# A change to a kernel

A Trainium2 kernel in Tile. Each change is traced through the code before it is run; then its result is given, and at the end why.

## The inputs

From the reference program:

~~~python
kernel_name = 'mk_seq_postln_d1_jaxref_r4_fa05a4'
~~~

The reference program's inputs, by name, type and shape:

~~~text
L0_attn_x: float32 [8, 1024, 256]
L0_attn_Wq: float32 [256, 256]
L0_attn_bq: float32 [256]
L0_attn_Wk: float32 [256, 256]
L0_attn_bk: float32 [256]
L0_attn_Wv: float32 [256, 256]
L0_attn_bv: float32 [256]
L0_attn_Wo: float32 [256, 256]
L0_attn_bo: float32 [256]
L0_ffn_router_w0: float32 [256, 32]
L0_ffn_wg0: float32 [32, 256, 128]
L0_ffn_wu0: float32 [32, 256, 128]
L0_ffn_wd0: float32 [32, 128, 256]
L0_ffn_router_w1: float32 [256, 32]
L0_ffn_wg1: float32 [32, 256, 128]
L0_ffn_wu1: float32 [32, 256, 128]
L0_ffn_wd1: float32 [32, 128, 256]
~~~

## The kernel

This version passes the check below. Parts that the changes do not touch are left out, as marked.

~~~python
from collections import defaultdict
from contextlib import ExitStack, nullcontext
import numpy as np
import concourse.bass as bass
import concourse.tile as tile
from concourse import mybir
from concourse.bass import ds, ts
from concourse.masks import make_identity
from concourse._compat import with_exitstack
F32 = mybir.dt.float32
BF16 = mybir.dt.bfloat16
I32 = mybir.dt.int32
U32 = mybir.dt.uint32
AF = mybir.ActivationFunctionType
ALU = mybir.AluOpType
AX = mybir.AxisListType
P = 128
B, L, D = 8, 1024, 256
H, DH = 16, 16
E, HID, TOPK = 32, 128, 2
NG = H // 4
NTB = L // P
NT = B * NTB
NU = B * NG
CAP = B * L
BLK = 128
NBLK = B * L * TOPK // BLK + E
NOWHERE = 1 << 22
EPS = 1e-5
SPU = 2 * NTB
SPB = NG * SPU
LEAD = 4
KQ = 96
QPARTS = (0, 1, 2, 0, 1, 0)
KPARTS = (0, 0, 0, 1, 1, 2)
def bc(ap, axis, n):
    ap = ap.unsqueeze(axis)
    shape = list(ap.shape)
    shape[axis] = n
    return ap.to_broadcast(shape)
@with_exitstack
def postln_attn_moe_kernel(ctx: ExitStack, tc: tile.TileContext, x, Wq, bq, Wk, bk, Wv, bv, Wo, bo,
                           rw0, wg0, wu0, wd0, rw1, wg1, wu1, wd1, rope, out):
    nc = tc.nc
    PSUM = bass.MemoryType.PSUM
    const = ctx.enter_context(tc.tile_pool(name="const", bufs=1))
    dram = ctx.enter_context(tc.tile_pool(name="dram", bufs=1, space=bass.MemoryType.DRAM))
    xs = [dram.tile([E * CAP, D], F32, name=f"xs{g}") for g in range(2)]
    md = [dram.tile([E * CAP, 2], F32, name=f"md{g}") for g in range(2)]
    yk = [dram.tile([2 * B * L + NBLK * BLK, D], F32, name=f"yk{g}") for g in range(2)]
    yd = dram.tile([B * L, D], F32, name="yd")
    qd = [dram.tile([H, 6, DH // 2, 2 * L], BF16, name=f"qd{i}") for i in range(2)]
    kd = [dram.tile([H, 6, DH // 2, 2 * L], BF16, name=f"kd{i}") for i in range(2)]
    avd = [dram.tile([H, 32, L], F32, name=f"avd{i}") for i in range(2)]
    rzd = [dram.tile([P, 64], F32, name=f"rzd{i}") for i in range(2)]
    xv = x.rearrange("b l d -> (b l) d").rearrange("(t p) d -> p t d", p=P)
    ydv = yd.rearrange("(t p) d -> p t d", p=P)
    order = tc.keep_in_program_order
    def load(dst, src):
        return order(nc.sync.dma_start(dst, src))
    ident = const.tile([P, P], F32, name="ident")
    make_identity(nc, ident)
    epsc = const.tile([P, 1], F32, name="epsc")
    nc.vector.memset(epsc, EPS)
    iota_e = const.tile([P, E], F32, name="iota_e")
    nc.gpsimd.iota(iota_e, pattern=[[1, E]], base=0, channel_multiplier=0,
                   allow_small_or_imprecise_dtypes=True)
    iota_p = const.tile([P, 1], F32, name="iota_p")
    nc.gpsimd.iota(iota_p, pattern=[[1, 1]], base=0, channel_multiplier=1,
                   allow_small_or_imprecise_dtypes=True)
    count = const.tile([P, 2 * E], F32, name="count")
    nc.vector.memset(count, 0.0)
    attn, after = ExitStack(), ExitStack()
    wpool = attn.enter_context(tc.tile_pool(name="wpool", bufs=1))
    cs = wpool.tile([P, 2, L], F32, name="cs")
    wqT = wpool.tile([P, 2, 2, P], F32, name="wqT")
    wkT = wpool.tile([P, 2, 2, P], F32, name="wkT")
    wvT = wpool.tile([P, 2, D], F32, name="wvT")
    bqc = wpool.tile([P, 2], F32, name="bqc")
    bkc = wpool.tile([P, 2], F32, name="bkc")
    identb = wpool.tile([P, P], BF16, name="identb")
    nc.vector.tensor_copy(identb, ident)
    vt = [wpool.tile([P, NTB, H, DH + 1], F32, name=f"vt{i}") for i in range(2)]
    qs = [wpool.tile([KQ + 3, 4, L], BF16, name=f"qs{i}") for i in range(3)]
    ks = [wpool.tile([KQ + 3, 4, L], BF16, name=f"ks{i}") for i in range(3)]
    def right(name, bufs):
        return after.enter_context(tc.tile_pool(name=name, bufs=bufs, side="right"))
    t1, t2, w4 = right("t1", 1), right("t2", 2), right("w4", 3)
    woT = t1.tile([P, 2, D], F32, name="woT")
    wr = t1.tile([P, 2, 2 * E], F32, name="wr")
    bob = t1.tile([P, D], F32, name="bob")
    zero = t1.tile([P, D], F32, name="zero")
    nowhere = t1.tile([P, E, 2], F32, name="nowhere")
    onesb = t1.tile([P, P], BF16, name="onesb")
    nc.vector.memset(onesb, 1.0)
    before = t1.tile([P, P], BF16, name="before")
    nc.gpsimd.memset(before, 1.0)
    nc.gpsimd.affine_select(out=before, in_=before, compare_op=ALU.is_gt, fill=0.0, base=0,
                            pattern=[[1, P]], channel_multiplier=-1)
    iota_t = t1.tile([P, NT], F32, name="iota_t")
    nc.gpsimd.iota(iota_t, pattern=[[2 * P, NT]], base=0, channel_multiplier=2,
                   allow_small_or_imprecise_dtypes=True)
    iota_k = t1.tile([P, 2], F32, name="iota_k")
    nc.gpsimd.iota(iota_k, pattern=[[1, 2]], base=0, channel_multiplier=0,
                   allow_small_or_imprecise_dtypes=True)
    p2 = after.enter_context(tc.tile_pool(name="p2", bufs=2, space=PSUM))
    p1 = attn.enter_context(tc.tile_pool(name="p1", bufs=3, space=PSUM))
    pa = attn.enter_context(tc.tile_pool(name="pa", bufs=1, space=PSUM))
    w8 = attn.enter_context(tc.tile_pool(name="w8", bufs=4))
    def ps2(name):
        return p2.tile([P, 2, 512], F32, tag="p2", name=name)
    def wide(name):
        return w8.tile([P, 2, L], F32, tag="w8", name=name)
    xin = {}
    def load_x(b):
        xin[b] = w8.tile([P, NTB, D], F32, tag="w8", name=f"xin{b}")
        load(xin[b], xv[:, ts(b, NTB), :])
    av = pa.tile([P, 512], F32, name="av")
    nc.vector.memset(av, 0.0)
    with tc.tile_pool(name="wload", bufs=1) as wl:
        wn = {}
        for name in "kqvo":
            wn[name] = wl.tile([P, 2, D], F32, name=f"w{name}")
# ... lines 124 to 126 left out
        load_x(0)
        for v, dst in ((bk, bkc), (bq, bqc)):
            for a in range(2):
                nc.scalar.dma_start(dst[:, a : a + 1], v.rearrange("(h a i) -> a h i", a=2, i=DH // 2)[a])
        load(cs, rope)
        for name in "vo":
            load(wn[name], w[name].rearrange("(c p) i -> p c i", p=P))
        bvc = wl.tile([P, 2], F32, name="bvc")
        load(bvc, bv.rearrange("(c p) -> p c", p=P))
        bo1 = wl.tile([P, D], F32, name="bo1")
        load(bo1, bo.partition_broadcast(P))
        for g, r in enumerate((rw0, rw1)):
            load(wr[:, :, ts(g, E)], r.rearrange("(c p) e -> p c e", p=P))
        for name, dst in (("k", wkT), ("q", wqT), ("v", wvT), ("o", woT)):
            ps = ps2(f"wT{name}")
            for ic in range(2):
                for oc in range(2):
                    nc.tensor.transpose(ps[:, ic, ts(oc, P)], wn[name][:, oc, ts(ic, P)], ident)
            for ic in range(2):
                if name in "qk":
                    for a in range(2):
                        nc.vector.tensor_copy(
                            dst[:, ic, a, :].rearrange("p (h i) -> p h i", h=H),
                            ps[:, ic, 0:D].rearrange("p (h a i) -> p h a i", a=2, i=DH // 2)[:, :, a, :])
                else:
                    nc.vector.tensor_copy(dst[:, ic, :], ps[:, ic, 0:D])
        bvr = wl.tile([P, 2, P], F32, name="bvr")
        nc.vector.memset(bvr, 1.0)
        for c in range(2):
            nc.vector.tensor_scalar_mul(bvr[:, c, :], bvr[:, c, :], bvc[:, c : c + 1])
        ps = ps2("psbo")
        for c in range(2):
            nc.tensor.matmul(ps[:, 0, 0:D], bvr[:, c, :], woT[:, c, :], start=(c == 0), stop=(c == 1))
        nc.vector.tensor_tensor(bob, bo1, ps[:, 0, 0:D], ALU.add)
    for i in range(3):
        nc.gpsimd.memset(ks[i][KQ : KQ + 3, :, :], 1.0)
    for v in vt:
        nc.gpsimd.memset(v[:, :, :, DH:], 1.0)
    nc.gpsimd.memset(zero, 0.0)
    nc.gpsimd.memset(nowhere[:, :, 0], float(NOWHERE))
    nc.gpsimd.memset(nowhere[:, :, 1], 0.0)
    a1 = attn.enter_context(tc.tile_pool(name="a1", bufs=1))
    a2 = attn.enter_context(tc.tile_pool(name="a2", bufs=2))
    a3 = attn.enter_context(tc.tile_pool(name="a3", bufs=3))
    ptp = attn.enter_context(tc.tile_pool(name="ptp", bufs=4))
    def zeros(g, q):
        def first(a):
            return a.rearrange("(e n) d -> n e d", e=E)[0:P]
        load(first(xs[g])[:, ts(q, 8), :], bc(zero, 1, 8))
        if q == 0:
            load(first(md[g]), nowhere)
    xT, raw, tmp = {}, {}, {}
    def make_xT(b, half):
        if half == 0:
            xT[b] = wide(f"xT{b}")
        ps = ps2(f"psx{b}_{half}")
        for t in range(4):
            for ic in range(2):
                nc.tensor.transpose(ps[:, ic, ts(t, P)], xin[b][:, half * 4 + t, ts(ic, P)], ident)
        nc.scalar.copy(xT[b][:, :, ts(half, 512)], ps)
    def project_qk(b, op, half):
        if half == 0:
            raw[b, op] = wide(f"raw{b}_{op}")
        ps = ps2(f"psqk{b}_{op}_{half}")
        w, bias = ((wqT, bqc), (wkT, bkc))[op]
        for a in range(2):
            for ic in range(2):
                nc.tensor.matmul(ps[:, a, :], w[:, ic, a, :], xT[b][:, ic, ts(half, 512)],
                                 start=(ic == 0), stop=(ic == 1))
        for a in range(2):
            nc.scalar.activation(raw[b, op][:, a, ts(half, 512)], ps[:, a, :], AF.Identity,
                                 bias=bias[:, a : a + 1])
    def rotate(b, op, eng):
        r = raw.pop((b, op))
        t = wide(f"rt{b}_{op}")
        cos, sin = cs[:, 0, :], cs[:, 1, :]
        for a in range(2):
            eng.tensor_tensor(t[:, a, :], r[:, a, :], sin, ALU.mult)
        for a in range(2):
            eng.tensor_tensor(r[:, a, :], r[:, a, :], cos, ALU.mult)
        eng.tensor_tensor(r[:, 0, :], r[:, 0, :], t[:, 1, :], ALU.subtract)
        eng.tensor_tensor(r[:, 1, :], r[:, 1, :], t[:, 0, :], ALU.add)
        h, m, l = raw[b, op] = [ptp.tile([P, 2, L], BF16, tag="pt", name=f"pt{b}_{op}_{i}") for i in range(3)]
        eng.tensor_copy(h, r)
        eng.tensor_tensor(r, r, h, ALU.subtract)
        eng.tensor_copy(m, r)
        eng.tensor_tensor(l, r, m, ALU.subtract)
    def store_parts(b, op, heads):
        pt = raw[b, op]
        dst, parts = ((qd, QPARTS), (kd, KPARTS))[op]
        rows = ds(heads.start * 8, len(heads) * 8)
        for i in sorted(range(6), key=lambda i: parts[i]):
            load(dst[b % 2][heads.start : heads.stop, i], pt[parts[i]][rows].rearrange("p a t -> p (a t)"))
    def load_stack(u, op):
        b, g = divmod(u, NG)
        src, dst = ((qd, qs), (kd, ks))[op]
        load(dst[u % 3][0:KQ], src[b % 2][ts(g, 4)].rearrange("h b i (a t) -> (b i a) h t", a=2))
    def project_v(b, half):
        ps = ps2(f"psv{b}_{half}")
        v4 = ps.rearrange("p a (c d) -> p (a c) d", d=D)
        for t in range(4):
            for ic in range(2):
                nc.tensor.matmul(v4[:, t, :], xT[b][:, ic, ts(half * 4 + t, P)], wvT[:, ic, :],
                                 start=(ic == 0), stop=(ic == 1))
        nc.scalar.copy(vt[b % 2][:, ts(half, 4), :, 0:DH], v4.rearrange("p t (h i) -> p t h i", h=H))
    negm, negp = {}, {}
    def max_tile(m):
        v, k = divmod(m, 2 * NTB)
        u, half = divmod(v, 2)
        t, j = divmod(k, 4)
        if k == 0:
            negm[v] = a2.tile([P, NTB // 2, 4], F32, tag="negm", name=f"negm{v}")
        ps = ps2(f"psm{v}_{k}")
        for c in range(2):
            nc.tensor.matmul(ps[:, c, :], qs[u % 3][0:KQ, j, ds(half * 512 + t * P, P)],
                             ks[u % 3][0:KQ, j, ts(c, 512)], start=True, stop=True)
        nc.vector.tensor_reduce(negm[v][:, t, j : j + 1], ps.rearrange("p a n -> p (a n)"), AX.X,
                                ALU.max, negate=True)
    def max_split(v):
        n = negm.pop(v)
        negp[v] = pt = a2.tile([P, NTB // 2, 3, 4], BF16, tag="negp", name=f"negp{v}")
        nc.vector.tensor_copy(pt[:, :, 0, :], n)
        nc.vector.tensor_tensor(n, n, pt[:, :, 0, :], ALU.subtract)
        nc.vector.tensor_copy(pt[:, :, 1, :], n)
        nc.vector.tensor_tensor(pt[:, :, 2, :], n, pt[:, :, 1, :], ALU.subtract)
    def max_turn(v):
        u, half = divmod(v, 2)
        pt = negp.pop(v)
        ps = p2.tile([P, L], BF16, tag="p2", name=f"psn{v}")
        for t in range(NTB // 2):
            nc.tensor.transpose(ps[0:12, ts(t, P)], pt[:, t].rearrange("p s j -> p (s j)"), identb)
        nm = a2.tile([12, 512], BF16, tag="nm", name=f"nm{v}")
        nc.scalar.copy(nm, ps[0:12, 0:512])
        load(qs[u % 3][KQ : KQ + 3, :, ts(half, 512)], nm)
    es = {}
    def score(u, s, j):
        half, c = divmod(s, NTB)
        if j == 0:
            es[u, s] = a3.tile([P, 4, 512], F32, tag="es", name=f"es{u}_{s}")
        ps = p1.tile([P, 512], F32, tag="p1", name=f"pss{u}_{s}_{j}")
        nc.tensor.matmul(ps, ks[u % 3][:, j, ts(c, P)], qs[u % 3][:, j, ts(half, 512)],
                         start=True, stop=True)
        nc.scalar.activation(es[u, s][:, j, :], ps, AF.Exp, scale=DH ** -0.5)
    def values(u, s):
        half, c = divmod(s, NTB)
        b, g = divmod(u, NG)
        e = es.pop((u, s))
        for j in range(4):
            nc.tensor.matmul(av[ds(32 * j, DH + 1), :], vt[b % 2][:, c, 4 * g + j, :], e[:, j, :],
                             start=(c == 0), stop=(c == NTB - 1))
        if c == NTB - 1:
            ev = a2.tile([P, 512], F32, tag="ev", name=f"ev{u}_{half}")
            nc.scalar.copy(ev, av)
            load(avd[b % 2][ts(g, 4), :, ts(half, 512)], ev)
    def layernorm_stats(pool, rows, n, name):
        st = pool.tile([P, n, 6], F32, tag="bst", name=f"bst{name}")
        mv = pool.tile([P, n, 2], F32, tag="mv", name=f"mv{name}")
        for i in range(n):
            nc.vector.bn_stats(st[:, i, :], rows[:, i, :])
            nc.vector.bn_aggr(mv[:, i, :], st[:, i, :])
        nc.scalar.activation(mv[:, :, 1], mv[:, :, 1], AF.Sqrt, bias=epsc)
        nc.vector.reciprocal(mv[:, :, 1], mv[:, :, 1])
        return mv
    NH = NTB // 2
    S = 2 * NH
    class Tail:
        def __init__(self, b, half):
            self.b, self.half = b, half
            self.nm = f"{b}_{half}"
            self.tiles = ds(b * NTB + half * NH, NH)
            self.slots = ts(half, S)
        def load_rows(self):
            self.rows = t2.tile([P, NH, D], F32, tag="rows", name=f"rows{self.nm}")
            load(self.rows, xv[:, self.tiles, :])
        def add_bo(self):
            nc.gpsimd.tensor_tensor(self.rows, self.rows, bc(bob, 1, NH), ALU.add)
        def sums(self):
            src = avd[self.b % 2][:, :, ts(self.half, 512)]
            self.z = t1.tile([P, 64], F32, tag="z", name=f"z{self.nm}")
            load(self.z, src[:, DH, :].rearrange("h (t n) -> h t n", n=64))
            self.at = w4.tile([P, 2, 512], F32, tag="w4", name=f"at{self.nm}")
            for c in range(2):
                load(self.at[:, c, :], src[ts(c, 8), 0:DH, :])
        def inverse(self):
            rz = rzd[self.half]
            nc.vector.reciprocal(self.z, self.z)
            load(rz, self.z)
            self.rz = w4.tile([P, 2, 512], F32, tag="w4", name=f"rz{self.nm}")
            for c in range(2):
                load(self.rz[:, c, :], bc(rz.rearrange("(h t) n -> h (t n)", h=H)[ts(c, 8)], 1, DH))
        def scale(self):
            nc.vector.tensor_tensor(self.at, self.at, self.rz, ALU.mult)
        def out_proj(self, t):
            ps = ps2(f"pso{self.nm}_{t}")
            for i in range(2):
                for c in range(2):
                    nc.tensor.matmul(ps[:, i, 0:D], self.at[:, c, ts(t + i, P)], woT[:, c, :],
                                     start=(c == 0), stop=(c == 1))
            r = self.rows[:, t : t + 2, :]
            nc.vector.tensor_tensor(r, ps[:, :, 0:D], r, ALU.add)
        def stats(self):
            self.mv = layernorm_stats(t2, self.rows, NH, f"a{self.nm}")
        def norm(self):
            for i in range(NH):
                nc.vector.tensor_scalar(self.rows[:, i, :], self.rows[:, i, :], self.mv[:, i, 0:1],
                                        self.mv[:, i, 1:2], op0=ALU.subtract, op1=ALU.mult)
        def keep(self):
            load(ydv[:, self.tiles, :], self.rows)
        def logits(self):
            ps = ps2(f"pst{self.nm}")
            for t in range(NH):
                for ic in range(2):
                    nc.tensor.transpose(ps[:, ic, ts(t, P)], self.rows[:, t, ts(ic, P)], ident)
            self.yT = yT = w4.tile([P, 2, 512], F32, tag="w4", name=f"yT{self.nm}")
            nc.scalar.copy(yT, ps)
        def logits_b(self):
            self.lg = t1.tile([P, NH, 2 * E], F32, tag="lg", name=f"lg{self.nm}")
            pl = ps2(f"psl{self.nm}")
            for t in range(NH):
                for ic in range(2):
                    nc.tensor.matmul(pl[:, 0, ts(t, 2 * E)], self.yT[:, ic, ts(t, P)], wr[:, ic, :],
                                     start=(ic == 0), stop=(ic == 1))
            nc.scalar.copy(self.lg.rearrange("p t e -> p (t e)"), pl[:, 0, 0 : NH * 2 * E])
        def softmax(self):
            lg = self.lg.rearrange("p t (g e) -> p (t g) e", g=2)
            m = t1.tile([P, S], F32, tag="rm", name=f"rm{self.nm}")
            nc.vector.tensor_reduce(m, lg, AX.X, ALU.max)
            nc.vector.tensor_tensor(lg, lg, bc(m, 2, E), ALU.subtract)
            nc.scalar.activation(lg, lg, AF.Exp)
            nc.vector.tensor_reduce(m, lg, AX.X, ALU.add)
            nc.vector.reciprocal(m, m)
            nc.vector.tensor_tensor(lg, lg, bc(m, 2, E), ALU.mult)
        def top(self):
            self.m8 = t1.tile([P, S, 8], F32, tag="m8", name=f"m8{self.nm}")
            self.i8 = t1.tile([P, S, 8], U32, tag="i8", name=f"i8{self.nm}")
            lg = self.lg.rearrange("p t (g e) -> p (t g) e", g=2)
            for s in range(S):
                nc.vector.max(self.m8[:, s, :], lg[:, s, :])
                nc.vector.max_index(self.i8[:, s, :], self.m8[:, s, :], lg[:, s, :])
        def chosen(self):
            i8 = self.i8[:, :, 0:2].rearrange("p (t g) k -> p t g k", g=2)
            m8 = self.m8[:, :, 0:2].rearrange("p (t g) k -> p t g k", g=2)
            self.ix = ix = t1.tile([P, NH, 2, 2], F32, tag="ix", name=f"ix{self.nm}")
            nc.vector.tensor_copy(ix, i8)
            self.mt = mt = t2.tile([P, NH, 2, 2, 2], F32, tag="mt", name=f"mt{self.nm}")
# ... lines 372 to 375 left out
            self.oh = oh = t1.tile([P, NH, 2, 2, E], F32, tag="oh", name=f"oh{self.nm}")
# ... lines 377 to 379 left out
        def ranks_a(self):
            oh = self.oh.rearrange("p t g k e -> p (t g) k e")
            self.c = c = t1.tile([P, NH, 2 * E], BF16, tag="rc", name=f"rc{self.nm}")
            self.cum = cum = t1.tile([P, NH + 1, 2 * E], BF16, tag="rcum", name=f"rcum{self.nm}")
            nc.vector.tensor_tensor(c.rearrange("p t (g e) -> p (t g) e", g=2), oh[:, :, 0, :], oh[:, :, 1, :],
                                    ALU.add)
            nc.vector.memset(cum[:, 0, :], 0.0)
            for t in range(NH):
                nc.vector.tensor_tensor(cum[:, t + 1, :], cum[:, t, :], c[:, t, :], ALU.add)
        def ranks_b(self):
# ... lines 390 to 397 left out
            r = t1.tile([P, NH, 2 * E], F32, tag="rr", name=f"rr{self.nm}")
# ... lines 399 to 403 left out
            rk = t1.tile([P, NH * 4], F32, tag="rk", name=f"rk{self.nm}")
            nc.vector.tensor_reduce(rk, oh.rearrange("p t g k e -> p (t g k) e"), AX.X, ALU.add)
            self.spos = t2.tile([P, NH * 4], I32, tag="spos", name=f"spos{self.nm}")
            nc.vector.scalar_tensor_tensor(self.spos, self.ix.rearrange("p t g k -> p (t g k)"), float(CAP),
                                           rk, op0=ALU.mult, op1=ALU.add)
        def scatter(self, t, g, dst, src, name):
            for k in range(2):
                s = (t * 2 + g) * 2 + k
                sca = order(nc.gpsimd.indirect_dma_start(
                    out=dst[g][:, :],
                    out_offset=bass.IndirectOffsetOnAxis(ap=self.spos[:, s : s + 1], axis=0),
                    in_=src(k), in_offset=None))
                tc.declare_no_dep(sca.ins, group=f"{name}{g}", reason="each row has a slot of its own")
                tc.add_to_no_dep_group(f"{name}{g}", sca.ins)
        def scatter_rows(self, t, g):
            self.scatter(t, g, xs, lambda k: self.rows[:, t, :], "rows")
        def scatter_meta(self, t, g):
            self.scatter(t, g, md, lambda k: self.mt[:, t, g, k, :], "meta")
        def tasks(self):
# ... lines 423 to 426 left out
            yield 4, self.scale
            yield 5, lambda: self.out_proj(0)
            yield 7, lambda: self.out_proj(2)
            yield 9, self.stats
            yield 10, self.norm
# ... lines 432 to 439 left out
            for g in range(2):
                wait = 8 * g + (1000 * g if self.b == B - 1 else 0)
                for t in range(NH):
                    yield 22 + 2 * t + wait, lambda t=t, g=g: self.scatter_rows(t, g)
                for t in range(NH):
                    yield 39 + 2 * t + wait, lambda t=t, g=g: self.scatter_meta(t, g)
    todo = defaultdict(list)
    def at(step, task):
        todo[step].append(task)
    for b in range(1, B):
        s0 = SPB * (b - 1) - 8
        at(s0 - 4, lambda b=b: load_x(b))
        for half in range(2):
            at(s0 + half, lambda b=b, h=half: make_xT(b, h))
            for op in range(2):
                at(s0 + 2 + 4 * op + 2 * half, lambda b=b, o=op, h=half: project_qk(b, o, h))
            at(SPB * (b - 1) + 2 + 2 * half, lambda b=b, h=half: project_v(b, h))
        for op in range(2):
            at(s0 + 6 + 6 * op, lambda b=b, o=op: rotate(b, o, nc.gpsimd))
            at(s0 + 20 + 14 * op, lambda b=b, o=op: store_parts(b, o, range(H)))
    for u in range(2, NU):
        for op in range(2):
            at(SPU * (u - 2), lambda u=u, o=op: load_stack(u, o))
    for v in range(2 * NU):
        at(NTB * v - LEAD, lambda v=v: max_split(v))
        at(NTB * v - LEAD + 1, lambda v=v: max_turn(v))
    for b in range(B):
        for half in range(2):
            for s, task in Tail(b, half).tasks():
                at(SPB * (b + 1) - NTB * (1 - half) + 1 + s, task)
    def run(step):
        for task in todo.pop(step, []):
            task()
    for half in range(2):
        make_xT(0, half)
    for op in (1, 0):
        for half in range(2):
            project_qk(0, op, half)
    for op in (1, 0):
        rotate(0, op, nc.vector)
        store_parts(0, op, range(4))
        load_stack(0, op)
        store_parts(0, op, range(4, H))
    for op in (1, 0):
        load_stack(1, op)
    for half in range(2):
        project_v(0, half)
    for i in range(8):
        g, q = divmod(i, 4)
        at(8 * i, lambda g=g, q=q: zeros(g, q))
    NS = SPU * NU
    for step in range(-NTB - LEAD, NS + 1):
        m = 2 * (step + NTB + LEAD)
        more = m < 4 * NTB * NU
        u, s = divmod(step, SPU)
        live = 0 <= step < NS
        if live:
            score(u, s, 0)
# ... lines 498 to 503 left out
        if more:
            max_tile(m + 1)
        if step >= 1:
            values(*divmod(step - 1, SPU))
        run(step)
    attn.close()
    weights = ((wg0, wu0, wd0), (wg1, wu1, wd1))
    def load_experts(pool, g):
        wgu = pool.tile([P, E, 2, 2, HID], F32, name=f"wgu{g}")
        wdn = pool.tile([P, E, D], F32, name=f"wdn{g}")
        def part(q, i):
            es = ts(q, 2)
            if i == 2:
                load(wdn[:, es, :], weights[g][2][es].rearrange("e p f -> p e f"))
            else:
                load(wgu[:, es, i].rearrange("p e j f -> p e (j f)"),
                     weights[g][i][es].rearrange("e (p j) f -> p e (j f)", j=2))
        return (wgu, wdn), [lambda q=q, i=i: part(q, i) for q in range(E // 2) for i in range(3)]
    kp = ctx.enter_context(tc.tile_pool(name="kp", bufs=1))
    far = kp.tile([P, 1], F32, name="far")
    nc.vector.memset(far, float(NOWHERE))
    m2 = ctx.enter_context(tc.tile_pool(name="m2", bufs=2))
    m3 = ctx.enter_context(tc.tile_pool(name="m3", bufs=3))
    m4 = ctx.enter_context(tc.tile_pool(name="m4", bufs=4))
    m8 = ctx.enter_context(tc.tile_pool(name="m8", bufs=9))
    ex0, dpx = ExitStack(), ExitStack()
    wts = [None, None]
    wts[0], parts = load_experts(ex0.enter_context(tc.tile_pool(name="we0", bufs=1)), 0)
    dp = dpx.enter_context(tc.tile_pool(name="dp", bufs=1))
    d2 = dpx.enter_context(tc.tile_pool(name="d2", bufs=2))
    for i, part in enumerate(parts):
        at(NS + 5 + i // 4, part)
    for step in sorted(todo):
        run(step)
    def small(shape, name, dt=F32):
        return dp.tile(shape, dt, name=name)
    def keep(shape, name, dt=F32):
        return kp.tile(shape, dt, name=name)
# ... lines 542 to 547 left out
    ends, step = nb, 1
# ... lines 549 to 552 left out
        ends, step = nxt, 2 * step
# ... lines 554 to 557 left out
    NC = -(-NBLK // P)
    blk = small([P, 3, 2, NC], "blk")
    for g in range(2):
        for c in range(NC):
            o = d2.tile([P, E], F32, tag="bo", name=f"bo{g}_{c}")
            o2 = d2.tile([P, E], F32, tag="bo2", name=f"bo2{g}_{c}")
            v = d2.tile([P, 4], F32, tag="bv", name=f"bv{g}_{c}")
# ... lines 565 to 576 left out
            nc.vector.tensor_tensor(v[:, 3:4], v[:, 0:1], v[:, 2:3], ALU.min)
            nc.vector.tensor_tensor(ov, v[:, 0:1], v[:, 3:4], ALU.subtract)
            nc.vector.scalar_tensor_tensor(r0, e, float(CAP), v[:, 3:4], op0=ALU.mult, op1=ALU.add)
    sel = small([P, 2, P], "sel")
# ... lines 581 to 586 left out
    for i in range(3):
        diag = d2.tile([P, 2 * NC, P], F32, tag="diag", name=f"diag{i}")
        for c in range(2 * NC):
            nc.vector.tensor_scalar_mul(diag[:, c, :], ident,
                                        blk[:, i].rearrange("p g c -> p (g c)")[:, c : c + 1])
        dst, lhs = (tab, sel[:, i, :]) if i < 2 else (pso, ones)
        nc.tensor.matmul(dst[:, 0 : 2 * NC * P], lhs, diag.rearrange("p i n -> p (i n)"), start=(i != 1),
                         stop=(i != 0))
    def rows_of(ps):
        return ps[:, 0 : 2 * NC * P].rearrange("p (g n) -> p g n", g=2)[:, :, 0:NBLK]
    br = keep([2, 2, NBLK], "br", I32)
    nc.vector.tensor_copy(br, rows_of(tab)[0:2])
    sh = keep([P, 2, NBLK], "sh", BF16)
    nc.vector.tensor_copy(sh, rows_of(pso))
    dpx.close()
    after.close()
    px = ctx.enter_context(tc.tile_pool(name="px", bufs=2, space=PSUM))
    pg = ctx.enter_context(tc.tile_pool(name="pg", bufs=2, space=PSUM))
    ph = ctx.enter_context(tc.tile_pool(name="ph", bufs=2, space=PSUM))
    py = ctx.enter_context(tc.tile_pool(name="py", bufs=2, space=PSUM))
    st, expert, row0 = {}, {}, {}
    xload = []
    AHEAD = 4
    def registers(engine, what, g, n, top, into, after):
        with tc.issue_after(after) if after is not None else nullcontext():
            _, v = nc.values_load_multi_w_load_instructions(
                br[what : what + 1, g, n : n + AHEAD], engines=[engine], min_val=0, max_val=top,
                skip_runtime_bounds_check_because="the table holds no others")
        for i in range(AHEAD):
            into[g, n + i] = v[i]
    def fetch(g, n):
        if n % AHEAD == 0:
            registers(mybir.EngineType.SP, 1, g, n, E * CAP - BLK, row0, xload[-1] if xload else None)
        r0 = row0.pop((g, n))
        xb = m4.tile([P, D], F32, tag="xb", name=f"xb{g}_{n}")
        load(xb, xs[g][ds(r0, BLK), :])
        mb = m8.tile([P, 2], F32, tag="mb", name=f"mb{g}_{n}")
        xload.append(load(mb, md[g][ds(r0, BLK), :]).ins)
        st[g, n] = [xb, mb]
    def turn(g, n):
        xb = st[g, n][0]
        ps = px.tile([P, 2, BLK], F32, tag="px", name=f"px{g}_{n}")
        for j in range(2):
            order(nc.tensor.transpose(ps[:, j, :], xb[:, j:D:2], ident))
        xbT = m3.tile([P, 2, BLK], F32, tag="xbT", name=f"xbT{g}_{n}")
        order(nc.vector.tensor_copy(xbT, ps))
        st[g, n].append(xbT)
    def up(g, n):
        xbT = st[g, n][2]
        wgu, _ = wts[g]
# ... lines 637 to 639 left out
        pgu = pg.tile([P, 512], F32, tag="pg", name=f"pgu{g}_{n}")
# ... lines 641 to 646 left out
        h = m2.tile([P, HID], F32, tag="h", name=f"h{g}_{n}")
# ... lines 648 to 650 left out
        at = m2.tile([P, 1], F32, tag="at", name=f"at{g}_{n}")
        order(nc.vector.scalar_tensor_tensor(at, iota_p, sh[:, g, n : n + 1], far, op0=ALU.is_lt, op1=ALU.mult))
        order(nc.vector.tensor_tensor(at, at, mb[:, 0:1], ALU.add))
        to = m8.tile([P, 1], I32, tag="to", name=f"to{g}_{n}")
        order(nc.vector.scalar_tensor_tensor(to, iota_p, float(2 * B * L + n * BLK), at, op0=ALU.add, op1=ALU.min))
        st[g, n] += [h, to]
    def turn_h(g, n):
        h = st[g, n][3]
        ps = ph.tile([P, BLK], F32, tag="ph", name=f"ph{g}_{n}")
        order(nc.tensor.transpose(ps, h, ident))
        hT = m2.tile([P, BLK], F32, tag="hT", name=f"hT{g}_{n}")
        order(nc.scalar.copy(hT, ps))
        st[g, n].append(hT)
    def down(g, n):
        _, mb, _, _, to, hT = st.pop((g, n))
        e = expert.pop((g, n))
        wdn = wts[g][1]
        pyt = py.tile([P, D], F32, tag="py", name=f"py{g}_{n}")
        order(nc.tensor.matmul(pyt, hT, wdn[:, ds(e, 1), :].rearrange("p e f -> p (e f)"), start=True,
                                    stop=True))
        yb = m3.tile([P, D], F32, tag="yb", name=f"yb{g}_{n}")
# ... lines 672 to 677 left out
    def group(g, between):
        for n in range(NBLK + 7):
            for lag, stage in ((0, fetch), (5, up), (3, turn), (6, turn_h), (7, down)):
                if 0 <= n - lag < NBLK:
                    stage(g, n - lag)
            between(n)
    wts[1], parts = load_experts(ctx.enter_context(tc.tile_pool(name="we1", bufs=1, side="right")), 1)
    def between(n):
        if n % 3 == 2 and n < 3 * len(parts):
            parts[n // 3]()
    group(0, between)
    ex0.close()
    fp = ctx.enter_context(tc.tile_pool(name="fp", bufs=1))
    f3 = ctx.enter_context(tc.tile_pool(name="f3", bufs=6))
    f4 = ctx.enter_context(tc.tile_pool(name="f4", bufs=4))
    acc = fp.tile([P, NT, D], F32, name="acc")
    ov = out.rearrange("b l d -> (b l) d").rearrange("(t p) d -> p t d", p=P)
    part = {}
    def rows_in(g, ct, i):
        if g == 0:
            load(acc[:, ts(i, ct), :], ydv[:, ts(i, ct), :])
        r = part[g, i] = f3.tile([P, 2, 2, D], F32, tag="r", name=f"r{g}_{i}")
        load(r[:, 0:ct].rearrange("p t k d -> p t (k d)"),
             yk[g][0 : 2 * B * L].rearrange("(t p k) d -> p t (k d)", p=P, k=2)[:, ts(i, ct), :])
    def pair(g, ct, i):
        r = part[g, i]
        nc.gpsimd.tensor_tensor(r[:, 0:ct, 0, :], r[:, 0:ct, 0, :], r[:, 0:ct, 1, :], ALU.add)
    def add(g, ct, i):
        rows = acc[:, ts(i, ct), :]
        nc.vector.tensor_tensor(rows, rows, part.pop((g, i))[:, 0:ct, 0, :], ALU.add)
    def between(n):
        ct, every = 2, 4
        i, k = divmod(n - 1, every)
        for when, lag, task in ((0, 0, rows_in), (1, 1, pair), (2, 2, add)):
            if k == when and 0 <= i - lag < NT // ct:
                task(0, ct, i - lag)
    group(1, between)
    CT = 2
    NF = NT // CT
# ... lines 717 to 719 left out
    for i in range(NF):
# ... lines 721 to 724 left out
        rows = acc[:, ts(i, CT), :]
        mv = layernorm_stats(f4, rows, CT, f"f{i}")
        nb = f4.tile([P, CT], F32, tag="nb", name=f"nbf{i}")
# ... lines 728 to 736 left out
def rope_table():
    inv = np.float32(1.0) / np.float32(10000.0) ** (np.arange(0, DH, 2, dtype=np.float32) / np.float32(DH))
    freqs = np.outer(inv, np.arange(L, dtype=np.float32))
    rows = np.stack([np.cos(freqs), np.sin(freqs)], axis=1).astype(np.float32)
    return np.ascontiguousarray(np.tile(rows, (H, 1, 1)))
_INS = ["L0_attn_x", "L0_attn_Wq", "L0_attn_bq", "L0_attn_Wk", "L0_attn_bk", "L0_attn_Wv", "L0_attn_bv",
        "L0_attn_Wo", "L0_attn_bo", "L0_ffn_router_w0", "L0_ffn_wg0", "L0_ffn_wu0", "L0_ffn_wd0",
        "L0_ffn_router_w1", "L0_ffn_wg1", "L0_ffn_wu1", "L0_ffn_wd1"]
def kernel(**inputs):
# ... lines 746 to 750 left out
    args = [nc.dram_tensor(name, a.shape, mybir.dt.from_np(a.dtype), kind="ExternalInput").ap()
            for name, a in arrays.items()]
    args.append(nc.dram_tensor("out_0_dram", (B, L, D), F32, kind="ExternalOutput").ap())
# ... lines 754 to 758 left out
~~~

## The check

Each version is built for the chip and then run in the instruction-level simulator with its race detector on. The run must end, and the outputs must be finite and agree with the reference within bounds. A version can fail by a data race, a semaphore race, a deadlock, NaN or inf, wrong values, a read of memory that it has not written, or a refusal by the build. The simulator fills memory that was never written with NaN and refuses most reads of bytes that still belong to an earlier tile. Tile gives a tile its slot at its first write; tiles of one tag take their slots in the order in which the code first writes them, while other ready work may be reordered; a deadlock over slots is found when the kernel is built. The race detector takes semaphore waits and drains, with what follows from them, as order. Queue order serves between TensorE's matmuls and transposes, except in the row-tile case below; on another engine it does not order a compute instruction's write after an earlier compute instruction's read, whatever the distance. It also counts as data races, when nothing orders them, two engines on one PSUM bank and 32-partition quadrant, reads included; two matmuls from different row tiles of one tiling mode into one bank and quadrant; and two Pool instructions in which different Q7 cores both read or both write the same 16 partitions, the cores being counted from each operand's start partition. A wait on an engine's compute instruction covers its earlier compute instructions. Most reads of SBUF or PSUM bytes last written under another tensor's name are refused, padding included.

## Change 1, to the kernel above

~~~diff
--- before.py
+++ after.py
@@ -8,6 +8,7 @@
 from concourse.masks import make_identity
 from concourse._compat import with_exitstack
 F32 = mybir.dt.float32
+F32R = mybir.dt.float32r
 BF16 = mybir.dt.bfloat16
 I32 = mybir.dt.int32
 U32 = mybir.dt.uint32
@@ -49,8 +50,8 @@
     md = [dram.tile([E * CAP, 2], F32, name=f"md{g}") for g in range(2)]
     yk = [dram.tile([2 * B * L + NBLK * BLK, D], F32, name=f"yk{g}") for g in range(2)]
     yd = dram.tile([B * L, D], F32, name="yd")
-    qd = [dram.tile([H, 6, DH // 2, 2 * L], BF16, name=f"qd{i}") for i in range(2)]
-    kd = [dram.tile([H, 6, DH // 2, 2 * L], BF16, name=f"kd{i}") for i in range(2)]
+    qd = [dram.tile([H, 2, 6, DH // 2, L], BF16, name=f"qd{i}") for i in range(2)]
+    kd = [dram.tile([H, 2, 6, DH // 2, L], BF16, name=f"kd{i}") for i in range(2)]
     avd = [dram.tile([H, 32, L], F32, name=f"avd{i}") for i in range(2)]
     rzd = [dram.tile([P, 64], F32, name=f"rzd{i}") for i in range(2)]
     xv = x.rearrange("b l d -> (b l) d").rearrange("(t p) d -> p t d", p=P)
@@ -70,27 +71,37 @@
                    allow_small_or_imprecise_dtypes=True)
     count = const.tile([P, 2 * E], F32, name="count")
     nc.vector.memset(count, 0.0)
-    attn, after = ExitStack(), ExitStack()
-    wpool = attn.enter_context(tc.tile_pool(name="wpool", bufs=1))
+    make, attn, after, rest = (ExitStack() for _ in range(4))
+    def pool(stack, name, bufs, side="left", **kw):
+        return stack.enter_context(tc.tile_pool(name=name, bufs=bufs, side=side, **kw))
+    t2 = pool(rest, "t2", 2, "right")
+    t1, w4 = pool(after, "t1", 1, "right"), pool(after, "w4", 4, "right")
+    a1, a2, a3 = (pool(attn, f"a{i}", i, "right") for i in (1, 2, 3))
+    qs, ks, vt, free = [None] * 3, [None] * 3, [None] * 2, {}
+    def ring(stack, i):
+        r = pool(stack, f"ring{i}", 1, "right")
+        qs[i], ks[i] = (r.tile([KQ + 3, 4, L], BF16, name=f"{n}{i}") for n in ("qs", "ks"))
+    def values_of(stack, i):
+        vt[i] = pool(stack, f"vt{i}", 1, "right").tile([P, NTB, H, DH + 1], F32, name=f"vt{i}")
+    ring(attn, (NU - 1) % 3)
+    values_of(attn, (B - 1) % 2)
+    for step, what, i in ((SPU * (NU - 1), ring, (NU - 2) % 3), (SPU * (NU - 2), ring, (NU - 3) % 3),
+                          (SPB * (B - 1), values_of, B % 2)):
+        free[step] = ExitStack()
+        what(free[step], i)
+    wpool = pool(make, "wpool", 1)
     cs = wpool.tile([P, 2, L], F32, name="cs")
-    wqT = wpool.tile([P, 2, 2, P], F32, name="wqT")
-    wkT = wpool.tile([P, 2, 2, P], F32, name="wkT")
-    wvT = wpool.tile([P, 2, D], F32, name="wvT")
+    wqT, wkT = ([wpool.tile([P, 2, 2, P], F32R, name=f"w{n}T{i}") for i in range(2)] for n in "qk")
+    wvT = [wpool.tile([P, 2, D], F32R, name=f"wvT{i}") for i in range(2)]
     bqc = wpool.tile([P, 2], F32, name="bqc")
     bkc = wpool.tile([P, 2], F32, name="bkc")
-    identb = wpool.tile([P, P], BF16, name="identb")
+    zero = wpool.tile([P, D], F32, name="zero")
+    nowhere = wpool.tile([P, E, 2], F32, name="nowhere")
+    identb = a1.tile([P, P], BF16, name="identb")
     nc.vector.tensor_copy(identb, ident)
-    vt = [wpool.tile([P, NTB, H, DH + 1], F32, name=f"vt{i}") for i in range(2)]
-    qs = [wpool.tile([KQ + 3, 4, L], BF16, name=f"qs{i}") for i in range(3)]
-    ks = [wpool.tile([KQ + 3, 4, L], BF16, name=f"ks{i}") for i in range(3)]
-    def right(name, bufs):
-        return after.enter_context(tc.tile_pool(name=name, bufs=bufs, side="right"))
-    t1, t2, w4 = right("t1", 1), right("t2", 2), right("w4", 3)
-    woT = t1.tile([P, 2, D], F32, name="woT")
+    woT = [t1.tile([P, 2, D], F32R, name=f"woT{i}") for i in range(2)]
     wr = t1.tile([P, 2, 2 * E], F32, name="wr")
     bob = t1.tile([P, D], F32, name="bob")
-    zero = t1.tile([P, D], F32, name="zero")
-    nowhere = t1.tile([P, E, 2], F32, name="nowhere")
     onesb = t1.tile([P, P], BF16, name="onesb")
     nc.vector.memset(onesb, 1.0)
     before = t1.tile([P, P], BF16, name="before")
@@ -103,18 +114,21 @@
     iota_k = t1.tile([P, 2], F32, name="iota_k")
     nc.gpsimd.iota(iota_k, pattern=[[1, 2]], base=0, channel_multiplier=0,
                    allow_small_or_imprecise_dtypes=True)
-    p2 = after.enter_context(tc.tile_pool(name="p2", bufs=2, space=PSUM))
-    p1 = attn.enter_context(tc.tile_pool(name="p1", bufs=3, space=PSUM))
-    pa = attn.enter_context(tc.tile_pool(name="pa", bufs=1, space=PSUM))
-    w8 = attn.enter_context(tc.tile_pool(name="w8", bufs=4))
+    p2 = pool(after, "p2", 2, space=PSUM)
+    p1 = pool(attn, "p1", 3, space=PSUM)
+    pa = pool(attn, "pa", 1, space=PSUM)
+    w4k = pool(make, "w4k", 2)
+    xp = pool(make, "xp", 1)
+    rp = pool(make, "rp", 3)
     def ps2(name):
         return p2.tile([P, 2, 512], F32, tag="p2", name=name)
-    def wide(name):
-        return w8.tile([P, 2, L], F32, tag="w8", name=name)
     xin = {}
-    def load_x(b):
-        xin[b] = w8.tile([P, NTB, D], F32, tag="w8", name=f"xin{b}")
-        load(xin[b], xv[:, ts(b, NTB), :])
+    def load_x(b, half):
+        xin[b, half] = w4k.tile([P, 4, D], F32, tag="xin", name=f"xin{b}_{half}")
+        load(xin[b, half], xv[:, ds(b * NTB + half * 4, 4), :])
+    def split(hi, lo, src):
+        nc.scalar.copy(hi, src)
+        nc.vector.tensor_tensor(lo, src, hi, ALU.subtract)
     av = pa.tile([P, 512], F32, name="av")
     nc.vector.memset(av, 0.0)
     with tc.tile_pool(name="wload", bufs=1) as wl:
@@ -124,7 +138,8 @@
         w = {"q": Wq, "k": Wk, "v": Wv, "o": Wo}
         for name in "kq":
             nc.scalar.dma_start(wn[name], w[name].rearrange("(c p) i -> p c i", p=P))
-        load_x(0)
+        for half in range(2):
+            load_x(0, half)
         for v, dst in ((bk, bkc), (bq, bqc)):
             for a in range(2):
                 nc.scalar.dma_start(dst[:, a : a + 1], v.rearrange("(h a i) -> a h i", a=2, i=DH // 2)[a])
@@ -133,6 +148,7 @@
             load(wn[name], w[name].rearrange("(c p) i -> p c i", p=P))
         bvc = wl.tile([P, 2], F32, name="bvc")
         load(bvc, bv.rearrange("(c p) -> p c", p=P))
+        wof = wl.tile([P, 2, D], F32, name="wof")
         bo1 = wl.tile([P, D], F32, name="bo1")
         load(bo1, bo.partition_broadcast(P))
         for g, r in enumerate((rw0, rw1)):
@@ -145,18 +161,19 @@
             for ic in range(2):
                 if name in "qk":
                     for a in range(2):
-                        nc.vector.tensor_copy(
-                            dst[:, ic, a, :].rearrange("p (h i) -> p h i", h=H),
-                            ps[:, ic, 0:D].rearrange("p (h a i) -> p h a i", a=2, i=DH // 2)[:, :, a, :])
+                        split(*(w[:, ic, a, :].rearrange("p (h i) -> p h i", h=H) for w in dst),
+                              ps[:, ic, 0:D].rearrange("p (h a i) -> p h a i", a=2, i=DH // 2)[:, :, a, :])
                 else:
-                    nc.vector.tensor_copy(dst[:, ic, :], ps[:, ic, 0:D])
+                    split(dst[0][:, ic, :], dst[1][:, ic, :], ps[:, ic, 0:D])
+                    if name == "o":
+                        nc.scalar.copy(wof[:, ic, :], ps[:, ic, 0:D])
         bvr = wl.tile([P, 2, P], F32, name="bvr")
         nc.vector.memset(bvr, 1.0)
         for c in range(2):
             nc.vector.tensor_scalar_mul(bvr[:, c, :], bvr[:, c, :], bvc[:, c : c + 1])
         ps = ps2("psbo")
         for c in range(2):
-            nc.tensor.matmul(ps[:, 0, 0:D], bvr[:, c, :], woT[:, c, :], start=(c == 0), stop=(c == 1))
+            nc.tensor.matmul(ps[:, 0, 0:D], bvr[:, c, :], wof[:, c, :], start=(c == 0), stop=(c == 1))
         nc.vector.tensor_tensor(bob, bo1, ps[:, 0, 0:D], ALU.add)
     for i in range(3):
         nc.gpsimd.memset(ks[i][KQ : KQ + 3, :, :], 1.0)
@@ -165,69 +182,69 @@
     nc.gpsimd.memset(zero, 0.0)
     nc.gpsimd.memset(nowhere[:, :, 0], float(NOWHERE))
     nc.gpsimd.memset(nowhere[:, :, 1], 0.0)
-    a1 = attn.enter_context(tc.tile_pool(name="a1", bufs=1))
-    a2 = attn.enter_context(tc.tile_pool(name="a2", bufs=2))
-    a3 = attn.enter_context(tc.tile_pool(name="a3", bufs=3))
-    ptp = attn.enter_context(tc.tile_pool(name="ptp", bufs=4))
+    ptp = pool(make, "ptp", 6)
     def zeros(g, q):
         def first(a):
             return a.rearrange("(e n) d -> n e d", e=E)[0:P]
         load(first(xs[g])[:, ts(q, 8), :], bc(zero, 1, 8))
         if q == 0:
             load(first(md[g]), nowhere)
-    xT, raw, tmp = {}, {}, {}
+    xT, raw, pt = {}, {}, {}
     def make_xT(b, half):
-        if half == 0:
-            xT[b] = wide(f"xT{b}")
         ps = ps2(f"psx{b}_{half}")
+        x = xin.pop((b, half))
         for t in range(4):
             for ic in range(2):
-                nc.tensor.transpose(ps[:, ic, ts(t, P)], xin[b][:, half * 4 + t, ts(ic, P)], ident)
-        nc.scalar.copy(xT[b][:, :, ts(half, 512)], ps)
+                nc.tensor.transpose(ps[:, ic, ts(t, P)], x[:, t, ts(ic, P)], ident)
+        xT[b, half] = [xp.tile([P, 2, 512], F32R, tag=f"xT{i}", name=f"xT{b}_{half}_{i}") for i in range(2)]
+        split(*xT[b, half], ps)
+    def products(out, lhs, rhs):
+        steps = [(i, j, c) for i, j in ((0, 0), (0, 1), (1, 0)) for c in range(2)]
+        for i, j, c in steps:
+            nc.tensor.matmul(out, lhs(i, c), rhs(j, c), start=(i, j, c) == steps[0], stop=(i, j, c) == steps[-1])
     def project_qk(b, op, half):
-        if half == 0:
-            raw[b, op] = wide(f"raw{b}_{op}")
+        x = xT[b, half]
         ps = ps2(f"psqk{b}_{op}_{half}")
         w, bias = ((wqT, bqc), (wkT, bkc))[op]
+        raw[b, op, half] = r = rp.tile([P, 2, 512], F32, tag="raw", name=f"raw{b}_{op}_{half}")
         for a in range(2):
-            for ic in range(2):
-                nc.tensor.matmul(ps[:, a, :], w[:, ic, a, :], xT[b][:, ic, ts(half, 512)],
-                                 start=(ic == 0), stop=(ic == 1))
+            products(ps[:, a, :], lambda i, c: w[i][:, c, a, :], lambda j, c: x[j][:, c, :])
         for a in range(2):
-            nc.scalar.activation(raw[b, op][:, a, ts(half, 512)], ps[:, a, :], AF.Identity,
-                                 bias=bias[:, a : a + 1])
-    def rotate(b, op, eng):
-        r = raw.pop((b, op))
-        t = wide(f"rt{b}_{op}")
-        cos, sin = cs[:, 0, :], cs[:, 1, :]
+            nc.scalar.activation(r[:, a, :], ps[:, a, :], AF.Identity, bias=bias[:, a : a + 1])
+    def rotate(b, op, half, eng):
+        r = raw.pop((b, op, half))
+        t = w4k.tile([P, 2, 512], F32, tag="rt", name=f"rt{b}_{op}_{half}")
+        cos, sin = (cs[:, i, ts(half, 512)] for i in range(2))
         for a in range(2):
             eng.tensor_tensor(t[:, a, :], r[:, a, :], sin, ALU.mult)
         for a in range(2):
             eng.tensor_tensor(r[:, a, :], r[:, a, :], cos, ALU.mult)
         eng.tensor_tensor(r[:, 0, :], r[:, 0, :], t[:, 1, :], ALU.subtract)
         eng.tensor_tensor(r[:, 1, :], r[:, 1, :], t[:, 0, :], ALU.add)
-        h, m, l = raw[b, op] = [ptp.tile([P, 2, L], BF16, tag="pt", name=f"pt{b}_{op}_{i}") for i in range(3)]
-        eng.tensor_copy(h, r)
+        h, m, l = pt[b, op, half] = [ptp.tile([P, 2, 512], BF16, tag="pt", name=f"pt{b}_{op}_{half}_{i}")
+                                     for i in range(3)]
+        copy = nc.scalar.copy if eng is nc.vector else eng.tensor_copy
+        copy(h, r)
         eng.tensor_tensor(r, r, h, ALU.subtract)
-        eng.tensor_copy(m, r)
+        copy(m, r)
         eng.tensor_tensor(l, r, m, ALU.subtract)
-    def store_parts(b, op, heads):
-        pt = raw[b, op]
+    def store_parts(b, op, half, heads=range(H)):
+        src = pt[b, op, half]
         dst, parts = ((qd, QPARTS), (kd, KPARTS))[op]
         rows = ds(heads.start * 8, len(heads) * 8)
         for i in sorted(range(6), key=lambda i: parts[i]):
-            load(dst[b % 2][heads.start : heads.stop, i], pt[parts[i]][rows].rearrange("p a t -> p (a t)"))
-    def load_stack(u, op):
+            load(dst[b % 2][heads.start : heads.stop, half, i], src[parts[i]][rows].rearrange("p a t -> p (a t)"))
+    def load_stack(u, op, half):
         b, g = divmod(u, NG)
         src, dst = ((qd, qs), (kd, ks))[op]
-        load(dst[u % 3][0:KQ], src[b % 2][ts(g, 4)].rearrange("h b i (a t) -> (b i a) h t", a=2))
+        load(dst[u % 3][0:KQ, :, ts(half, 512)],
+             src[b % 2][ts(g, 4), half].rearrange("h b i (a t) -> (b i a) h t", a=2))
     def project_v(b, half):
         ps = ps2(f"psv{b}_{half}")
         v4 = ps.rearrange("p a (c d) -> p (a c) d", d=D)
+        x = xT.pop((b, half))
         for t in range(4):
-            for ic in range(2):
-                nc.tensor.matmul(v4[:, t, :], xT[b][:, ic, ts(half * 4 + t, P)], wvT[:, ic, :],
-                                 start=(ic == 0), stop=(ic == 1))
+            products(v4[:, t, :], lambda i, c: x[i][:, c, ts(t, P)], lambda j, c: wvT[j][:, c, :])
         nc.scalar.copy(vt[b % 2][:, ts(half, 4), :, 0:DH], v4.rearrange("p t (h i) -> p t h i", h=H))
     negm, negp = {}, {}
     def max_tile(m):
@@ -316,12 +333,12 @@
                 load(self.rz[:, c, :], bc(rz.rearrange("(h t) n -> h (t n)", h=H)[ts(c, 8)], 1, DH))
         def scale(self):
             nc.vector.tensor_tensor(self.at, self.at, self.rz, ALU.mult)
+            self.a = [w4.tile([P, 2, 512], F32R, tag="w4", name=f"a{i}{self.nm}") for i in range(2)]
+            split(*self.a, self.at)
         def out_proj(self, t):
             ps = ps2(f"pso{self.nm}_{t}")
-            for i in range(2):
-                for c in range(2):
-                    nc.tensor.matmul(ps[:, i, 0:D], self.at[:, c, ts(t + i, P)], woT[:, c, :],
-                                     start=(c == 0), stop=(c == 1))
+            for k in range(2):
+                products(ps[:, k, 0:D], lambda i, c: self.a[i][:, c, ts(t + k, P)], lambda j, c: woT[j][:, c, :])
             r = self.rows[:, t : t + 2, :]
             nc.vector.tensor_tensor(r, ps[:, :, 0:D], r, ALU.add)
         def stats(self):
@@ -447,19 +464,23 @@
     def at(step, task):
         todo[step].append(task)
     for b in range(1, B):
-        s0 = SPB * (b - 1) - 8
-        at(s0 - 4, lambda b=b: load_x(b))
+        s0 = SPB * (b - 1) if b > 1 else -NTB - LEAD
         for half in range(2):
-            at(s0 + half, lambda b=b, h=half: make_xT(b, h))
-            for op in range(2):
-                at(s0 + 2 + 4 * op + 2 * half, lambda b=b, o=op, h=half: project_qk(b, o, h))
-            at(SPB * (b - 1) + 2 + 2 * half, lambda b=b, h=half: project_v(b, h))
-        for op in range(2):
-            at(s0 + 6 + 6 * op, lambda b=b, o=op: rotate(b, o, nc.gpsimd))
-            at(s0 + 20 + 14 * op, lambda b=b, o=op: store_parts(b, o, range(H)))
+            at(s0 - 4 + half, lambda b=b, h=half: load_x(b, h))
+            s = s0 + 7 * half
+            at(s, lambda b=b, h=half: make_xT(b, h))
+            for op in (1, 0):
+                at(s + 3 - 2 * op, lambda b=b, o=op, h=half: project_qk(b, o, h))
+                at(s + 3 - 2 * op, lambda b=b, o=op, h=half: rotate(b, o, h, nc.gpsimd))
+                at(s0 + 12 + 8 * half + 4 * (1 - op), lambda b=b, o=op, h=half: store_parts(b, o, h))
+            at(s + 5, lambda b=b, h=half: project_v(b, h))
+    for step, stack in free.items():
+        at(step, stack.close)
+    at(SPB * (B - 2) + 40, make.close)
     for u in range(2, NU):
-        for op in range(2):
-            at(SPU * (u - 2), lambda u=u, o=op: load_stack(u, o))
+        for half in range(2):
+            for op in (1, 0):
+                at(SPU * (u - 2), lambda u=u, o=op, h=half: load_stack(u, o, h))
     for v in range(2 * NU):
         at(NTB * v - LEAD, lambda v=v: max_split(v))
         at(NTB * v - LEAD + 1, lambda v=v: max_turn(v))
@@ -472,22 +493,27 @@
             task()
     for half in range(2):
         make_xT(0, half)
-    for op in (1, 0):
-        for half in range(2):
+        for op in (1, 0):
             project_qk(0, op, half)
-    for op in (1, 0):
-        rotate(0, op, nc.vector)
-        store_parts(0, op, range(4))
-        load_stack(0, op)
-        store_parts(0, op, range(4, H))
-    for op in (1, 0):
-        load_stack(1, op)
+            rotate(0, op, half, nc.gpsimd if (op, half) == (0, 1) else nc.vector)
+        project_v(0, half)
     for half in range(2):
-        project_v(0, half)
+        for op in (1, 0):
+            store_parts(0, op, half, range(4))
+            load_stack(0, op, half)
+    for half in range(2):
+        for op in (1, 0):
+            store_parts(0, op, half, range(4, H))
+    for half in range(2):
+        for op in (1, 0):
+            load_stack(1, op, half)
     for i in range(8):
         g, q = divmod(i, 4)
         at(8 * i, lambda g=g, q=q: zeros(g, q))
     NS = SPU * NU
+    for step in sorted(todo):
+        if step < -NTB - LEAD:
+            run(step)
     for step in range(-NTB - LEAD, NS + 1):
         m = 2 * (step + NTB + LEAD)
         more = m < 4 * NTB * NU
@@ -600,6 +626,7 @@
     nc.vector.tensor_copy(sh, rows_of(pso))
     dpx.close()
     after.close()
+    rest.close()
     px = ctx.enter_context(tc.tile_pool(name="px", bufs=2, space=PSUM))
     pg = ctx.enter_context(tc.tile_pool(name="pg", bufs=2, space=PSUM))
     ph = ctx.enter_context(tc.tile_pool(name="ph", bufs=2, space=PSUM))
~~~

### Trace

1. The hunks in order.
- `F32R` is a new dtype name.
- `qd`, `kd` go from `[H, 6, 8, 2L]` to `[H, 2, 6, 8, L]`, so each half of the sequence is contiguous.
- Pools are recut: `make` on the left (wpool, w4k, xp, rp, ptp), and `rest`, `after`, `attn` plus three `free` stacks on the right. `w4` goes from 3 to 4 buffers; `w8` goes away.
- The weights become hi/lo pairs in F32R through `split`; `wof` is an fp32 copy of Wo.T for the bias product.
- `load_x`, `make_xT`, `project_qk`, `rotate`, `store_parts` and `load_stack` work by halves. `ptp` goes from 4 slots of 4 KiB to 6 slots of 2 KiB.
- `products` makes six matmuls per output; `Tail.scale` splits `at` into `self.a`.
- The schedule for b >= 1 moves; `make.close` and the `free` closes become tasks.
- The prologue for batch 0 is reordered. Steps below -12 run before the main loop. `rest.close()` is added.

2. DRAM layout. `dst[b % 2][heads, half, i]` has shape [heads, 8, L], filled from `src[part][rows]` as (a t) with 2*512 = 1024 = L elements. `load_stack` reads `[ts(g,4), half]` as h, 6, 8, (a t) and forms (b i a) = 6*8*2 = 96 = KQ rows, each with 4 heads and 512 columns. Shapes agree on both sides.

3. Space, in bytes per partition. Left: const 960, wpool 21,824, w4k 16,384, xp 8,192, rp 12,288, together 59,648; then ptp 12,288 or wload 12,320, so at most 71,968. Right: t2 8,832, printed t1 tiles 12,608, w4 16,384, a1 256, a2 6,464, a3 24,576, rings 49,152, vt 17,408, together 135,680. The total is 207,648, against about 212,992 usable by the Trainium skill's SBUF page. The margin is about 5,200. No overflow can be formed from the printed lines.

4. Stack order of closes. NU = 32, SPU = 16, SPB = 64. On the right the last three opened are ring 0 (step 496), ring 2 (step 480) and vt0 (step 448), closed in the reverse order. Ring 2 last serves u = 29, whose final score is step 479. At step 480 `max_tile` is at m = 984, u = 30, on ring 0. Ring 0 serves u = 30, with `max_turn(61)` at step 485 and its last score at 495. vt0 serves b = 6, read last by `values(447)`, which precedes `run(448)`. `make.close` is at 424; the last `store_parts` of b = 7 is at 384+12+8+4 = 408. These places hold.

5. New operands. `split` does `nc.scalar.copy(hi, src)` and then subtracts `hi` in SBUF from `src` in PSUM: one PSUM input only, and a 4-byte output. `psbo` uses `bvr` and `wof`, both F32, so it does not mix dtypes. Each `products` group starts on its first step and stops on its sixth; in `project_v` two groups share a bank but run one after another on disjoint columns. How F32R rounds is not stated by the Trainium skill; the lo term is taken from the stored hi, so it follows whatever was stored.

6. xp and w4k. Each `xT` tag has one slot. In the prologue `make_xT(0,1)` needs `xT(0,0)` released; its last reader, `project_v(0, 0)`, is traced before, within the same half. For b = 1 the steps are -12 (make), -11 and -9 (qk), -7 (v), then -5 (make of half 1): the same pattern. `xin` has two slots, and the loads of b = 1 at -16 and -15 come after both `make_xT(0, ·)`. `rt` tiles end within their own rotate, and `raw` likewise. These close.

7. ptp in the prologue. `ptp = pool(make, "ptp", 6)`, and each rotate allocates three tiles of tag "pt". The prologue's first loop makes four rotates before any store:
- rotate(0,1,0): slots 0-2
- rotate(0,0,0): slots 3-5
- rotate(0,1,1): needs three more
- rotate(0,0,1): needs three more

Twelve tiles go through six slots. The first loop has no store, so does a release become possible later without needing the third rotate?

8. The release of pt(0,1,0) waits on all its readers. The last of them are `store_parts(0, 1, 0, range(4))` and, in the third loop, `store_parts(0, op, half, range(4, H))` for op = 1, half = 0. The tiles are read by both: `src[parts[i]][rows]` with rows 0-31 in the first and 32-127 in the second.

The stores in code order are:
 a. (op1, half0) heads 0-3, load_stack
 b. (op0, half0) heads 0-3, load_stack
 c. (op1, half1) heads 0-3, load_stack
 d. (op0, half1) heads 0-3, load_stack
 e. (op1, half0) heads 4-15, and so on.

Store c reads pt(0,1,1), which rotate(0,1,1) writes. That rotate's `copy(h, r)` is the first write of a tile that needs slot 0, held until e is done.

9. Could e be issued ahead of c? Tile may reorder other ready work, but every one of these goes through `return order(nc.sync.dma_start(dst, src))` with `order = tc.keep_in_program_order`, so e stays behind c on the sync engine. The cycle is: rotate(0,1,1) waits for slots 0-2; these wait for e; e waits behind c by program order; c waits for rotate(0,1,1). For slots 3-5 the reader in the same position is the heads 4-15 store of (op0, half0), also after c and d. First writes of the tag go in code order, so no other slot helps.

The removed prologue had `store_parts(0, op, range(4))` and `store_parts(0, op, range(4, H))` directly after each rotate, so the stores freeing the k parts preceded those of q; four slots served there. Here that order is gone, and twelve slots would be in use at once.

10. Is the steady state like this? For b = 1, rotate(1,1,1) at -4 waits for the store of (1,1,0) at step 0, which is later in code. Between them the sync queue has `max_turn(0)`'s load at -3, which does not need that rotate, and that store covers all heads at once. The half 0 stores at 0 and 4 precede the half 1 stores at 8 and 12. The cycle is confined to the prologue.

11. Weighing. Layout, space, closes and operand legality close on the printed lines, F32R's precision being the one soft point and met only in the values. The prologue cycle over tag "pt" is certain on every schedule that respects `order`, and it is met when the build allocates slots, before anything runs. The forecast is a deadlock found by the build.

Verdict before the run: it deadlocks (chance of passing: 4 in 100).

### Result

The version deadlocked.

~~~text
DeadlockException: Deadlock detected!
Tile rcum0_1_3690 (needed by I-3692, InstMemset from kernel.py::403) is waiting for a slot of tag 'rcum' of pool 't1' (bufs=1); all of that tag's slots are held by rcum0_0_3362.
Tile mt1_0_5735 (needed by I-5736, InstTensorTensor from kernel.py::390) is waiting for a slot of tag 'mt' of pool 't2' (bufs=2); all of that tag's slots are held by mt0_0_3287, mt0_1_3645.
Tile pt0_1_1_0_406 (needed by I-409, InstTensorCopy from kernel.py::227) is waiting for a slot of tag 'pt' of pool 'ptp' (bufs=6); all of that tag's slots are held by pt0_0_0_0_337, pt0_0_0_1_338, pt0_0_0_2_339, pt0_1_0_0_307, pt0_1_0_1_308, pt0_1_0_2_309.
If the tiles on a line above must be live at the same time, raise bufs= for their tag or give some of them another tag.
  line 781, in kernel: with tile.TileContext(nc) as tc:
~~~

## Trying a fix

Steps 7 to 9 found it: `pt0_1_1_0_406` lacks one of the 6 slots held by `pt0_1_0_*` and `pt0_0_0_*`. The `rcum` and `mt` lines look like followers. Twelve slots would overflow step 3's space, so half 0's stores must all precede half 1's.

~~~diff
--- before.py
+++ after.py
@@ -498,9 +498,7 @@
             rotate(0, op, half, nc.gpsimd if (op, half) == (0, 1) else nc.vector)
         project_v(0, half)
-    for half in range(2):
         for op in (1, 0):
             store_parts(0, op, half, range(4))
             load_stack(0, op, half)
-    for half in range(2):
         for op in (1, 0):
             store_parts(0, op, half, range(4, H))
~~~

Every reader of half 0's six `pt` tiles now precedes half 1's rotates in code and half 1's stores on the sync queue, so the slots come free and the cycle is gone. No tile or byte is added. For b >= 1 half 1 still waits for later stores, but nothing ordered before those needs it. The remaining risks are faults that the build had not reached: F32R operands and their values. Chance of passing: 72 in 100.

The patched version passed the check.

The pass confirms the reordering, step 10 for b >= 1, the space and the values; the patched version was not run on a chip. The patch cures the cycle. It gives up placing half 1's heads 0-3 ahead of half 0's heads 4-15 in the sync queue. "half 0's stores must all precede half 1's" is too strong: the op = 1 stores of half 1 need only op = 1's stores of half 0 ahead of them.

## Why change 1 failed

The deciding rule is that a slot is given to a new tile only after the last use of its old tile, while `order` (`tc.keep_in_program_order`) keeps the `load` DMAs in code order. That the slots are held comes from the message, the order from the code. In the prologue before the change, both stores of each `rotate` came before the next `rotate`, so four slots sufficed.

On a chip. The build stops while the instructions are being ordered, so no program exists and nothing reaches a chip.

The trace in hindsight. The trace's forecast was right. Steps 7 to 9 decided it and hold: twelve tiles through six slots, the `range(4, H)` stores as last readers, and `order` keeping them behind half 1's first store. Step 5 describes `split` only where its source is in PSUM, while `Tail.scale` passes it `self.at`, which is in SBUF.

The recount agrees for step 3 (59,648 left, 135,680 right, 207,648 in all) and for the closing steps 424, 448, 480 and 496 of step 4.

To carry over. When a change moves the first writes or the last uses of a tag's tiles, or alters its number of slots, find each new tile that must reuse a slot. Check whether the old tile's last use has to wait, by a kept program order or by a dependency, for that new tile's first write; if it does, and no other slot of the tag can come free, the build finds a deadlock.
